# A change to a kernel

A Trainium2 kernel in raw Bass. Each change is traced through the code before it is run; then its result is given, and at the end why.

## The inputs

From the reference program:

~~~python
kernel_name = 'mk_gnn_preln_d4_gnn_r32_426ea2'
~~~

The reference program's inputs, by name, type and shape:

~~~text
x: float32 [3125, 128]
src: int32 [50000]
dst: int32 [50000]
edge_attr_64: float32 [50000, 64]
L0_gnn_W: float32 [128, 128]
L0_gnn_b: float32 [128]
L0_gnn_gamma: float32 [128]
L0_gnn_beta: float32 [128]
L1_gnn_Wq: float32 [128, 128]
L1_gnn_bq: float32 [128]
L1_gnn_Wk: float32 [128, 128]
L1_gnn_bk: float32 [128]
L1_gnn_Wv: float32 [128, 128]
L1_gnn_bv: float32 [128]
L1_gnn_We: float32 [64, 128]
L1_gnn_Wskip: float32 [128, 128]
L1_gnn_bskip: float32 [128]
L1_gnn_g1: float32 [128]
L1_gnn_b1: float32 [128]
L1_gnn_g2: float32 [128]
L1_gnn_b2: float32 [128]
L1_gnn_Wf1: float32 [128, 512]
L1_gnn_bf1: float32 [512]
L1_gnn_Wf2: float32 [512, 128]
L1_gnn_bf2: float32 [128]
L2_gnn_fc1_w: float32 [384, 128]
L2_gnn_attn_l1: float32 [3, 128]
L2_gnn_attn_r1: float32 [3, 128]
L2_gnn_res1_w: float32 [384, 128]
L2_gnn_bias1: float32 [3, 128]
L2_gnn_fc2_w: float32 [128, 384]
L2_gnn_attn_l2: float32 [1, 128]
L2_gnn_attn_r2: float32 [1, 128]
L2_gnn_res2_w: float32 [128, 384]
L2_gnn_bias2: float32 [1, 128]
L3_gnn_Wl0: float32 [128, 128]
L3_gnn_Wr0: float32 [128, 128]
L3_gnn_b0: float32 [128]
L3_gnn_g0: float32 [128]
L3_gnn_be0: float32 [128]
L3_gnn_rm0: float32 [128]
L3_gnn_rv0: float32 [128]
L3_gnn_Wl1: float32 [128, 128]
L3_gnn_Wr1: float32 [128, 128]
L3_gnn_b1: float32 [128]
L3_gnn_g1: float32 [128]
L3_gnn_be1: float32 [128]
L3_gnn_rm1: float32 [128]
L3_gnn_rv1: float32 [128]
~~~

## The kernel

This version passes the check below. Parts that the changes do not touch are left out, as marked.

~~~python
from contextlib import ExitStack
import concourse.bass as bass
import numpy as np
from concourse import mybir
F32 = mybir.dt.float32
BF16 = mybir.dt.bfloat16
I32 = mybir.dt.int32
ALU = mybir.AluOpType
ACT = mybir.ActivationFunctionType
AX_X = mybir.AxisListType.X
P = 128
N, E, D, ED = 3125, 50000, 128, 64
NT = -(-N // P)
NP = NT * P
TURN = 4
TURNS = [(t, min(t + TURN, NT)) for t in range(0, NT, TURN)]
NJ = len(TURNS)
GC = 4
NG = -(-E // (P * GC))
CH = NG * GC
EP = CH * P
QA = 4
CQ = CH // QA
H1, C1 = 8, 16
H2 = 3
FF = 4 * D
BIG = 1.0e30
EPS = 1e-5
BANK = 512
# ... lines 30 to 32 left out
DG = 4
NGRP = -(-N // DG)
STEPS = CH + NGRP - 2
HALF = NGRP // 2
KEYS = NT * DG
BATCH = 8
NB = -(-STEPS // BATCH)
PER = P // BATCH
NC = -(-STEPS // P)
LAST = P // DG
UNITS = (NC - 1) * DG + 1
assert STEPS - (NC - 1) * P <= LAST and NB * BATCH - (NC - 1) * P <= LAST
SPAN = [(max(0, c * P - (CH - 2)), min(NGRP, (c + 1) * P)) for c in range(NC)]
# ... lines 46 to 52 left out
PIECES = NT // HI
# ... lines 54 to 63 stand in the diff
assert NG % 2 == 0 and CH % QA == 0 and CQ <= P
# ... lines 65 to 68 left out
        self.sem = sem
        self.base = {p: n * i for i, p in enumerate(passes)}
    def at(self, p, i, back=0):
        return self.base[p] + i - back + 1
# ... lines 73 to 75 left out
        self.base, self.total = {}, [0] * len(sems)
# ... lines 77 to 82 left out
    def at(self, p, g, before=0):
        return (g // self.ring + 1 - before) * self.each + self.base[p][g % self.ring]
class Steps:
    def __init__(self, names, base, turns=1):
        assert len(set(names)) == len(names), names
        self.base, self.n = base, len(names)
        self.index = {name: i for i, name in enumerate(names)}
        self.end = base + turns * self.n
    def at(self, name, turn=0):
        return self.base + self.index[name] + turn * self.n
# ... lines 93 to 98 left out
class Order:
    def __init__(self, sem):
        self.sem, self.n, self.place, self.seq = sem, 0, {}, {}
    def lay(self, stage, *names, apart=()):
        self.seq[stage] = []
# ... lines 104 to 110 left out
    def at(self, stage, name, j=NJ - 1):
        return self.place[stage, name, j]
def in_turns(order, stage, **steps):
    assert set(steps) == {name for name, _ in order.seq[stage]}, (stage, set(steps))
    for name, j in order.seq[stage]:
        steps[name](j)
def gnn_stack_kernel(nc, out, x, src, dst, edge_attr_64, **w):
    ctx = ExitStack()
    with ctx:
        def sb(name, shape, dt=F32):
            return ctx.enter_context(nc.sbuf_tensor(name, shape, dt))
        def sem(name):
            return ctx.enter_context(nc.semaphore(name))
# ... lines 124 to 139 left out
        ident = sb("ident", [P, P])
# ... lines 141 to 145 left out
        src_i = sb("src_i", [P, CH], I32)
# ... lines 147 to 149 left out
        first_i = sb("first_i", [CQ, QA], I32)
# ... lines 151 to 158 stand in the diff
        tot = sb("tot", [P, NT])
# ... lines 160 to 191 left out
        h_sb = sb("h_sb", [P, NT, D])
# ... lines 193 to 202 left out
        step_f = sb("step_f", [P, 3, NC])
        grp_row = sb("grp_row", [P, max(b - a for a, b in SPAN)])
        er_all = {"gat1": sb("er_all1", [P, NT, H2]), "gat2": sb("er_all2", [P, NT, 2])}
        def carve(t, items, start=0):
# ... lines 207 to 215 left out
        arena = sb("arena", [P, 29476])
        agg, scratch = arena[:, 0:10264], arena[:, 10264:21096]
        def place(at, parts, *dims):
            n = int(np.prod(dims))
            letters = "abcd"[:len(dims)]
            return arena[0:parts, at:at + n].rearrange(f"p ({' '.join(letters)}) -> p {' '.join(letters)}",
                                                       **dict(zip(letters, dims)))
# ... lines 223 to 264 left out
        xs0 = carve(arena, {"xs": (P, (NT, XW), BF16)}, adj_v)["xs"]
        vrow_at = adj_v + NT * XW // 2
        hn = carve(arena, {"hn": (P, (NT, D), F32)}, vrow_at)["hn"]
# ... lines 268 to 272 left out
        es, ed, key_i, lo_s = (early_steps[k] for k in ("es", "ed", "key_i", "lo_s"))
# ... lines 274 to 279 left out
        iota_rep, lo_t, key_t, hot_e, hot_k, dst_row = (
# ... lines 281 to 287 stand in the diff
        ring = carve(arena, {"ring": (P, (RING, HI * DG * P), BF16)}, ring_at)["ring"]
# ... lines 289 to 298 left out
        sel_of = {"gcn": sel_early, "sage1": sel_late, "sage2": sel_late}
# ... lines 300 to 309 stand in the diff
        logit = sb("logit", [P, 2, PB * H1])
# ... lines 311 to 316 left out
        by_node = carve(scratch, {k: (P, (NP,), F32) for k in ("nodes", "held", "run")})
        nodes, held, run = (by_node[k] for k in ("nodes", "held", "run"))
        ps = ctx.enter_context(nc.psum_tensor("ps", [P, 8 * BANK], F32))
        def bank(b, n=1):
            return ps[:, b * BANK:(b + n) * BANK]
        s_setup = sem("s_setup")
        s_load = sem("s_load")
# ... lines 324 to 332 stand in the diff
        wp = tuple(WEIGHTED)
        rows_in = RingSignal([sem(f"rows_in{i}") for i in range(RB)], wp, GC)
        starts_in = RingSignal([sem(f"starts_in{i}") for i in range(4)], ("attn",))
        attr_in = RingSignal([sem(f"attr_in{i}") for i in range(4)], ("attn",))
# ... lines 337 to 346 left out
        key_math = sem("key_math")
        step_keys = sem("step_keys")
        keys_ps = sem("keys_ps")
        keys_t = sem("keys_t")
# ... lines 351 to 381 left out
        col_ps, col_ex, col_done, col_back, col_out = (sem(f"col_{k}") for k in ("ps", "ex", "done", "back", "out"))
        s_fill = sem("s_fill")
        FILLS = 16 * 4
        ZERO_PARTS = 28
        ZEROS = 16 * (ZERO_PARTS + 1 + 1)
        s_sort_dve, s_sort_pool, s_sort_dma = sem("s_sort_dve"), sem("s_sort_pool"), sem("s_sort_dma")
        s_gather = sem("s_gather")
# ... lines 389 to 396 stand in the diff
                  ("bnb", 2), ("agb", 2), ("tab", 4), ("skp", 4), ("rsb", 2), ("nmb", 2))
# ... lines 398 to 429 left out
        def own_chain(name, names):
            return Steps(names, 0), sem(name)
# ... lines 432 to 438 stand in the diff
        in_c, s_in = own_chain("s_in", ["ps", "by_dl", "tiny", "read", "cum_ps", "tot", "cum", "max", "scan", "ex", "last"])
# ... lines 440 to 448 left out
        def bc(ap, shape):
            return ap.to_broadcast(shape)
        def tiles(ap, j):
            return ap[:, TURNS[j][0]:TURNS[j][1], :]
        def count(j):
            return TURNS[j][1] - TURNS[j][0]
        def part(ap, t):
            return ap[:, t * P:(t + 1) * P]
        def split_of(j, s):
            return xs0[:, TURNS[j][0]:TURNS[j][1], s * D:(s + 1) * D]
        def nodes_of(ap, j):
            return ap[..., TURNS[j][0] * P:TURNS[j][1] * P]
        def agg_of(p):
            return agg[:, 0:NT * width(p)].rearrange("p (t c) -> p t c", t=NT)
# ... lines 463 to 483 left out
        def _(sp):
            loads = [0]
            def load(dst_ap, src_ap):
                sp.dma_start(dst_ap, src_ap).then_inc(s_load, 16)
                loads[0] += 16
# ... lines 489 to 491 left out
            def edges(o, n):
                sp.dma_start(o, n).then_inc(s_edge_r, 16)
# ... lines 494 to 496 left out
            edges(dst_r[:, 0:3, :], by_row(dst[0:3 * CQ * P], 3))
# ... lines 498 to 503 stand in the diff
            listed(esrc[0:E].rearrange("(a n) -> a n", a=16), src.rearrange("(a n) -> a n", a=16))
# ... lines 505 to 524 left out
            def fill(o, i):
# ... lines 526 to 533 left out
            weights = [(t[:, :], w[k].rearrange("(a n) -> a n", a=1).to_broadcast([P, D]))
# ... lines 535 to 568 left out
            def zeros(t, parts, at, wide):
                n = EP * t.shape[1] // P // parts
                flat = t[0:EP, :].rearrange("(b p e) c -> b p (e c)", b=parts, p=P)
                sp.dma_start(flat[at].rearrange("p (a n) -> p a n", n=wide),
                             zrow[:, 0:wide].rearrange("p (a n) -> p a n", a=1).to_broadcast([P, n // wide, wide]))\
                  .then_inc(s_zero, 16)
            sp.wait_ge(step_idx, 1)
            sp.wait_ge(s_edges, EDGES)
# ... lines 577 to 596 stand in the diff
                store_adj(kept)
# ... lines 598 to 662 left out
                store_row(node_rows(row_tab["attn"], j), tiles(tab_gcn, j)[:, :, D:3 * D])
            edge_pass("attn")
            for j in range(NJ):
                sp.wait_ge(dve_o.sem, dve_o.at("attn", "el", j))
                store_row(node_rows(row_tab["gat1"], j), tiles(tab_attn, j))
                store_row(node_rows(er_tab["gat1"], j), tiles(er_all["gat1"], j))
# ... lines 669 to 671 left out
                store_row(node_rows(row_tab["gat2"], j), tiles(tab_gat1, j))
                store_row(node_rows(er_tab["gat2"], j), tiles(er_all["gat2"], j))
# ... lines 674 to 684 left out
            for j in range(NJ):
                t0, t1 = TURNS[j]
# ... lines 687 to 694 left out
        def _(pool):
# ... lines 696 to 701 left out
# ... lines 702 to 708 stand in the diff
            g.iota(node_i[:, :], pattern=[[P, NT]], base=0, channel_multiplier=1)
# ... lines 710 to 716 left out
# ... lines 717 to 724 stand in the diff
            unsorted_pool = pool.value_load(unsorted_i[0:1, 0:1], min_val=0, max_val=EP)
            with pool.If(unsorted_pool > 0):
# ... lines 727 to 732 stand in the diff
# ... lines 733 to 735 left out
                g.iota(run[:, :].bitcast(I32), pattern=[[1, NP]], base=0, channel_multiplier=0).then_inc(s_sort_pool, 1)
# ... lines 737 to 766 left out
            pool.wait_ge(s_edges, EDGES)
            pool.wait_ge(step_idx, 1)
            for ch in range(NC):
# ... lines 770 to 772 left out
# ... lines 773 to 780 stand in the diff
                return bc(row.rearrange("p (a c) -> p a c", a=1), [P, count(j), D])
# ... lines 782 to 788 left out
                def step(j):
                    pool.wait_ge(act_o.sem, act_o.at(stage, after, j))
                    gt(tiles(y, j), tiles(y, j), fb(row, j), ALU.mult).then_inc(pool_o.sem, 1)
                return step
            def shift_rows(stage, y, after, row):
                def step(j):
                    pool.wait_ge(pool_o.sem, pool_o.at(stage, after, j))
                    gt(tiles(y, j), tiles(y, j), fb(row, j), ALU.add).then_inc(pool_o.sem, 1)
# ... lines 797 to 806 left out
                    pool.wait_ge(dve_o.sem, dve_o.at("attn", "el", j - 2))
# ... lines 808 to 838 left out
                pool.wait_ge(dve_o.sem, dve_o.at("attn", "el", j))
# ... lines 840 to 846 left out
        def _(act):
            a = nc.scalar
            def copy(o, i):
                return a.activation(o, i, ACT.Copy)
# ... lines 851 to 854 left out
            act.dma_start(dst_r[0:FULL - 3 * CQ, 3, :], by_blocks(dst[3 * CQ * P:FULL * P])).then_inc(s_edge_r, 16)
            act.dma_start(prev_r[0:FULL - 3 * CQ, 3, :], by_blocks(dst[3 * CQ * P - 1:FULL * P - 1])).then_inc(s_edge_r, 16)
# ... lines 857 to 870 stand in the diff
            act.wait_ge(s_steps, chains["prep"].at("cast"))
# ... lines 872 to 874 left out
            i.then_inc(s_ln, 1)
            act.wait_ge(s_ln, ln_c.at("neg"))
            a.activation(less, total, ACT.Copy, scale=-1.0 / D).then_inc(s_ln, 1)
# ... lines 878 to 893 left out
            with nc.allow_non_contiguous_dma(reason="the break that opens the next block"):
                act.dma_start(breaks[0:CQ - 1, P:P + 1], brk_r[1:CQ, 0, 0:1]).then_inc(s_brk, 16)
# ... lines 896 to 898 left out
            act.wait_ge(s_ln, ln_c.at("h"))
            for t in range(NT):
                i = a.activation(h_sb[:, t, :], x_sb[:, t, :], ACT.Relu, scale=rs[:, 1, t:t + 1], bias=nm[:, 1, t:t + 1])
# ... lines 902 to 916 stand in the diff
                ch, at = b // PER, b % PER * BATCH
# ... lines 918 to 925 left out
# ... lines 926 to 933 stand in the diff
                    a.activation(bn_a[:, :, :], bn_a[:, :, :], ACT.Sqrt).then_inc(s_bn, 1)
            act.wait_ge(adj_out[0], 16 * (NC // 2))
            def pick(i):
                for dl in range(DG):
                    act.wait_ge(picked, i * 2 * DG + dl + 1)
                    copy(agg_t[:, dl:HALF * DG:DG], bank(dl)[:, 0:HALF]).then_inc(agg_done, 1)
# ... lines 940 to 1008 left out
                def step(j):
                    t0, t1 = TURNS[j]
                    act.wait_ge(dve_o.sem, dve_o.at(stage, after, j))
                    a.activation(sd[:, k, t0:t1], mv[:, k, t0:t1, 1], ACT.Sqrt, bias=eps_c[:, :]).then_inc(act_o.sem, 1)
                return step
            def normed(stage, k, after, x_in, y_out, func):
                def step(j):
                    act.wait_ge(dve_o.sem, dve_o.at(stage, after, j))
                    for t in range(*TURNS[j]):
                        i = a.activation(y_out[:, t, :], x_in[:, t, :], func, scale=rs[:, k, t:t + 1], bias=nm[:, k, t:t + 1])
                    i.then_inc(act_o.sem, 1)
                return step
            def turned(stage, after, o, b):
                def step(j):
                    act.wait_ge(pe_o.sem, pe_o.at(stage, after, j))
                    copy(o(j), bank(b(j))[:, 0:count(j) * P]).then_inc(act_o.sem, 1)
# ... lines 1025 to 1044 left out
                def step(j):
                    act.wait_ge(pe_o.sem, pe_o.at("attn", f"f{o}", j))
                    a.activation(nodes_of(hid[:, o, :], j), bank(1 + o)[:, 0:count(j) * P], ACT.Gelu, bias=b_f1[:, o:o + 1])\
                        .then_inc(act_o.sem, 1)
# ... lines 1049 to 1058 left out
                act.wait_ge(pe_o.sem, pe_o.at("gat1", "tr", j))
# ... lines 1060 to 1063 left out
                    act.wait_ge(pe_o.sem, pe_o.at("gat1", "lin", j))
                    if j >= 2:
                        act.wait_ge(dve_o.sem, dve_o.at("gat1", "elu", j - 2))
# ... lines 1067 to 1074 left out
                act.wait_ge(act_o.sem, act_o.at("gat1", "neg", j))
# ... lines 1076 to 1080 left out
                def step(j):
                    act.wait_ge(after_eng.sem, after_eng.at(stage, after, j))
                    copy(xs1[:, TURNS[j][0]:TURNS[j][1], 0, :], tiles(h_sb, j)).then_inc(act_o.sem, 1)
                return step
            def middle(stage):
                def step(j):
                    act.wait_ge(dve_o.sem, dve_o.at(stage, "r1", j))
                    copy(xs1[:, TURNS[j][0]:TURNS[j][1], 1, :], tiles(part2, j)).then_inc(act_o.sem, 1)
# ... lines 1089 to 1092 left out
                def step(j):
                    act.wait_ge(pe_o.sem, pe_o.at(stage, "la", j))
                    for k, t in enumerate(range(*TURNS[j])):
                        i = a.activation(h_sb[:, t, :], part(bank(6), k), ACT.Copy, scale=cnt_r[:, t:t + 1])
                    i.then_inc(act_o.sem, 1)
# ... lines 1098 to 1106 left out
        def _(pe):
            mm = nc.tensor.matmul
# ... lines 1109 to 1147 left out
            for turn in range(HTURNS):
# ... lines 1149 to 1177 stand in the diff
                    lhs = adj[:, ch % 2, t * DG + dl, :] if ch < NC - 1 else adj_end[:, t * P:(t + 1) * P]
                    i = mm(bank(4 + n % 4)[:, 0:3 * D + 1], lhs, xs0[:, t, 0:3 * D + 1], start=t == 0, stop=t == NT - 1)
                i.then_inc(spmm_done, 1)
            pe.wait_ge(keys_t, 2)
            for b in range(NB):
# ... lines 1183 to 1185 left out
                for e in range(BATCH):
# ... lines 1187 to 1194 stand in the diff
                    if a0 < a1:
                        off = SPAN_AT[ch] - SPAN[ch][0]
                        g0 = half * HALF
                        i = mm(bank(2 + half)[0:DG, a0 - g0:a1 - g0], vdeg[:, ch, :], sel_b[:, off + a0:off + a1],
                               start=ch == DEG_FROM[half], stop=ch == DEG_TO[half], skip_group_check=True)
# ... lines 1200 to 1206 stand in the diff
                    pe.wait_ge(v_done, DEG_LATE * DG)
# ... lines 1208 to 1210 left out
            pe.wait_ge(v_done, UNITS)
# ... lines 1212 to 1256 left out
                        pe.wait_ge(dve_o.sem, dve_o.at(stage, "r2", (t1 - 1) // TURN))
# ... lines 1258 to 1388 left out
                def step(j):
                    after(j)
                    free(j)
                    for k, t in enumerate(range(*TURNS[j])):
                        i = nc.tensor.transpose(part(bank(b(j)), k), src[:, t, :], ident[:, :])
                    i.then_inc(pe_o.sem, 1)
# ... lines 1395 to 1424 left out
                def step(j):
                    of_act("attn", "yc")(j)
                    of_act("attn", f"g{o}", 1)(j)
                    mm(bank(1 + o)[:, 0:count(j) * P], w_f1[:, o * P:(o + 1) * P], nodes_of(yt_attn, j), start=True, stop=True)\
                        .then_inc(pe_o.sem, 1)
# ... lines 1430 to 1454 left out
                        i = nc.tensor.transpose(part(bank(h), k), agg_of("gat1")[:, t, h * D:(h + 1) * D], ident[:, :])
# ... lines 1456 to 1479 left out
                    def step(j):
                        after(j)
                        freed(j)
                        for k, t in enumerate(range(*TURNS[j])):
                            m = mm(part(bank(b), k), lhs(j, k, t), rhs, start=True, stop=True)
                        m.then_inc(pe_o.sem, 1)
# ... lines 1486 to 1492 left out
        def _(dve):
# ... lines 1494 to 1517 left out
            with dve.If(unsorted_dve > 0):
# ... lines 1519 to 1552 left out
                ts(rank_i[:, 1, :], rank[:, :], float(P), None, ALU.add).then_inc(s_sort_dve, 1)
                dve.wait_ge(s_sort_dve, 3 * CH + 6)
                ts(rank_i[:, 2, :], rank_i[:, 0, :], P - 1, None, ALU.bitwise_xor).then_inc(s_sort_dve, 1)
                dve.wait_ge(s_sort_dve, 3 * CH + 7)
# ... lines 1557 to 1562 stand in the diff
            v.tensor_copy(dst_f[:, :], ps[:, BANK:BANK + CH]).then_inc(s_steps, 1)
# ... lines 1564 to 1571 stand in the diff
            ts(val_i[:, :], val_i[:, :], 2, None, ALU.logical_shift_right).then_inc(step_cmp, 1)
# ... lines 1573 to 1584 left out
            v.tensor_copy(lo_f[:, :], part_i[:, 0, :]).then_inc(s_bits, 1)
            v.tensor_copy(hi_f[:, :], part_i[:, 1, :]).then_inc(s_bits, 1)
            tt(brk_r[:, :, :], dst_r[:, :, :], prev_r[:, :, :], ALU.not_equal).then_inc(s_bits, 1)
            dve.wait_ge(s_bits, bits_c.at("brk2"))
            ts(brk_r[:, :, :], brk_r[:, :, :], -BIG, None, ALU.mult).then_inc(s_bits, 1)
            def hot(turn):
                slot, at = turn % 2, turn * WIDE
# ... lines 1592 to 1598 stand in the diff
                           ALU.is_equal)
                i.then_inc(s_hot, 1)
            dve.wait_ge(s_bits, bits_c.at("brk"))
            for turn in range(HTURNS):
                hot(turn)
                if turn == HTURNS // 2:
                    dve.wait_ge(s_ln, ln_c.at("rs"))
                    v.reciprocal(rs[:, 1, :], sd[:, 1, :]).then_inc(s_ln, 1)
# ... lines 1607 to 1654 stand in the diff
            bn_pick = lambda s, i: rows[f"L3_gnn_{s}{i}"][:, :] if isinstance(s, str) else s[:, i, :]
            def bn_step(name):
                if name == "var":
                    dve.wait_ge(s_load, LOADED)
                    ts(b1c[:, 1, :], b1c[:, 0, :], -1.0, None, ALU.mult)
                    for i in range(2):
                        last = ts(bn_a[:, i, :], rows[f"L3_gnn_rv{i}"][:, :], EPS, None, ALU.add)
                else:
                    dve.wait_ge(s_bn, bn_c.at(name))
                    if name == "rs":
                        last = v.reciprocal(bn_a[:, :, :], bn_a[:, :, :])
                    else:
                        o, x0, y0, op = {"a": (bn_a, bn_a, "g", ALU.mult), "b1": (bn_b, "b", "rm", ALU.subtract),
                                         "b2": (bn_b, bn_b, bn_a, ALU.mult), "b3": (bn_b, bn_b, "be", ALU.add)}[name]
# ... lines 1669 to 1681 stand in the diff
# ... lines 1682 to 1686 left out
                tt(hot_k[:, b % 3, :, :], iota_rep[:, 0:KEYS, :],
                   bc(key.rearrange("p (a s) -> p a s", a=1), [P, KEYS, BATCH]), ALU.is_equal).then_inc(hot_done, 1)
            def same(g):
                r = g % UNROLL
                dve.wait_ge(dst_row_in.of(r), dst_row_in.at("gcn", g))
                if g >= UNROLL:
                    dve.wait_ge(same_out.of(r), same_out.at("gcn", g, 1))
                tt(same_b[:, r, :, :], dst_row[:, r, :, ::-1],
                   bc(dst_i[:, g * GC:(g + 1) * GC].rearrange("p (k c) -> p k c", c=1), [P, GC, P]), ALU.is_equal)\
                    .then_inc(same_done.sem, 1)
# ... lines 1697 to 1723 left out
            def pick(i):
# ... lines 1725 to 1748 stand in the diff
            dve.wait_ge(built, NB)
# ... lines 1750 to 1950 left out
                def step(j):
                    dve.wait_ge(dve_o.sem, dve_o.at(stage, after, j))
                    for t in range(*TURNS[j]):
                        i = v.bn_stats(bn[:, k, t, :], x_in[:, t, :])
                    i.then_inc(dve_o.sem, 1)
                return step
            def joined(stage, k, after):
                def step(j):
                    dve.wait_ge(dve_o.sem, dve_o.at(stage, after, j))
                    for t in range(*TURNS[j]):
                        i = v.bn_aggr(mv[:, k, t, :], bn[:, k, t, :])
                    i.then_inc(dve_o.sem, 1)
                return step
            def inverse(stage, k, after):
                def step(j):
                    t0, t1 = TURNS[j]
                    dve.wait_ge(act_o.sem, act_o.at(stage, after, j))
                    v.reciprocal(rs[:, k, t0:t1], sd[:, k, t0:t1]).then_inc(dve_o.sem, 1)
                return step
            def offset(stage, k, after):
                def step(j):
                    t0, t1 = TURNS[j]
                    dve.wait_ge(dve_o.sem, dve_o.at(stage, after, j))
                    stt(nm[:, k, t0:t1], mv[:, k, t0:t1, 0], -1.0, rs[:, k, t0:t1], ALU.mult, ALU.mult).then_inc(dve_o.sem, 1)
                return step
            def by_turn(after_eng, stage, after, o, a_in, b_in, op):
                def step(j):
                    dve.wait_ge(after_eng.sem, after_eng.at(stage, after, j))
                    tt(o(j), a_in(j), b_in(j), op).then_inc(dve_o.sem, 1)
# ... lines 1980 to 2021 left out
                    o = tiles(y_attn, j).rearrange("p k (h c) -> p k h c", h=heads) if p == "attn" else n
# ... lines 2023 to 2026 left out
                dve.wait_ge(pe_o.sem, pe_o.at("attn", "elr", j))
                el_v = bank(7)[:, 0:count(j) * 2 * H2].rearrange("p (k l h) -> p k l h", l=2, h=H2)
                v.tensor_copy(tiles(tab_attn, j)[:, :, D:D + H2], el_v[:, :, 0, :])
                v.tensor_copy(tiles(er_all["gat1"], j), el_v[:, :, 1, :]).then_inc(dve_o.sem, 1)
# ... lines 2031 to 2044 left out
                dve.wait_ge(act_o.sem, act_o.at("gat1", "ex", j))
# ... lines 2046 to 2053 left out
                    v.tensor_copy(er_all["gat2"][:, t, :], f[:, D:D + 2])
# ... lines 2055 to 2059 left out
                def step(j):
                    dve.wait_ge(act_o.sem, act_o.at(stage, after, j))
                    tt(tiles(part2, j), tiles(h_sb, j), xs1[:, TURNS[j][0]:TURNS[j][1], 0, :], ALU.subtract)\
                        .then_inc(dve_o.sem, 1)
                return step
            def split2(stage):
                def step(j):
                    x_j = xs1[:, TURNS[j][0]:TURNS[j][1], :, :]
                    dve.wait_ge(act_o.sem, act_o.at(stage, "mid", j))
                    tt(x_j[:, :, 2, :], tiles(part2, j), x_j[:, :, 1, :], ALU.subtract).then_inc(dve_o.sem, 1)
                return step
            in_turns(dve_o, "gat2", **weighted("gat2"),
                     yr=by_turn(dve_o, "gat2", "num", lambda j: tiles(agg_of("gat2"), j)[:, :, 0:D],
                                lambda j: tiles(agg_of("gat2"), j)[:, :, 0:D], on(h_sb), ALU.add),
                     xad=by_turn(dve_o, "gat2", "yr", on(x_sb), lambda j: tiles(agg_of("gat2"), j)[:, :, 0:D], on(x_sb), ALU.add),
# ... lines 2075 to 2119 left out
~~~

## The check

Each version is built for the chip and then run in the instruction-level simulator with its race detector on. The run must end, and the outputs must be finite and agree with the reference within bounds. A version can fail by a data race, a semaphore race, a deadlock, NaN or inf, wrong values, a read of memory that it has not written, or a refusal by the build. The simulator fills memory that was never written with NaN and refuses most reads of bytes that still belong to an earlier tile.

## Change 1, to the kernel above

~~~diff
--- before.py
+++ after.py
@@ -54,10 +54,14 @@
 XW = 3 * D + 2
 FULL = E // P
 WIDE = 2 * BATCH
-LOW = P // 2
 HTURNS = -(-CH // WIDE)
 DEG_LATE = NC - 2
 RING = 9
+SAME0 = 20
+SOON = 2
+LATE_AT = 5
+def groups_by(b):
+    return max(0, b - SAME0) * NG // (NB - SAME0)
 PIECE = [(c, t, t + HI) for c in range(NC - 1) for t in range(0, NT, HI)] + [(NC - 1, 0, 13), (NC - 1, 13, NT)]
 NPIECE = len(PIECE)
 LANDED = [max(i for i, q in enumerate(PIECE) if q[0] == c) + 1 for c in range(NC)]
@@ -151,8 +155,6 @@
         span_m = sb("span_m", [H1, 4, CH])
         spread = sb("spread", [H1, P])
         deg = sb("deg", [P, 2, NT])
-        halves = sb("halves", [LOW, P + LOW])
-        by_low = sb("by_low", [LOW, 2 * NT])
         vdeg = sb("vdeg", [P, NC, DG], BF16)
         norm = sb("norm", [P, 2, NT])
         cnt_r = sb("cnt_r", [P, NT])
@@ -281,7 +283,7 @@
             work[k] for k in ("iota_rep", "lo_t", "key_t", "hot_e", "hot_k", "dst_row"))
         block_i = dst_row[:, 0, :, :].rearrange("p k e -> p (k e)")[:, 0:CH]
         hist_at = work_at + P * BATCH // 2 + NC * P
-        hists = carve(arena, {"hot_lo": (P, (2, LOW, WIDE), BF16), "hot_hi": (P, (2, 2 * NT, WIDE), BF16)}, hist_at)
+        hists = carve(arena, {"hot_lo": (P, (2, P, WIDE), BF16), "hot_hi": (P, (2, NT, WIDE), BF16)}, hist_at)
         hot_lo, hot_hi = hists["hot_lo"], hists["hot_hi"]
         agg_t = carve(arena, {"agg_t": (P, (NP,), F32)})["agg_t"]
         ring_at = 25 * (D + 1) + 7
@@ -300,10 +302,11 @@
         xs_of = {"gcn": xs0, "sage1": xs1, "sage2": xs1}
         prep = carve(agg, {k: (CQ, (QA, P), dt) for k, dt in (("src_r", I32), ("dst_r", I32), ("prev_r", I32),
                                                               ("src_rf", F32), ("dst_rf", F32), ("brk_r", F32))}
-                     | {"dst_fl": (H1, (2, CH), F32), "part_i": (P, (2, CH), I32),
+                     | {"part_i": (P, (2, CH), I32),
                         "lo_f": (P, (CH,), BF16), "hi_f": (P, (CH,), BF16), "raw": (P, (16, D), F32)})
         src_r, dst_r, prev_r, src_rf, dst_rf, brk_r = (prep[k] for k in ("src_r", "dst_r", "prev_r", "src_rf", "dst_rf", "brk_r"))
-        dst_fl, part_i, lo_f, hi_f = (prep[k] for k in ("dst_fl", "part_i", "lo_f", "hi_f"))
+        part_i, lo_f, hi_f = (prep[k] for k in ("part_i", "lo_f", "hi_f"))
+        dst_fl = place(7100, H1, 2, CH)
         raw = prep["raw"]
         same_b = sb("same_b", [P, UNROLL, GC, P], BF16)
         z_b = sb("z_b", [P, GC, H2])
@@ -324,9 +327,10 @@
         s_store = sem("s_store")
         s_steps = sem("s_steps")
         s_edge_r, s_edges, s_x, s_wt, s_brk = (sem(f"s_{k}") for k in ("edge_r", "edges", "x", "wt", "brk"))
-        EDGE_R, EDGES, X_IN, WTS, BRKS = 16 * 11, 16 * 7, 16 * 2, 16 * 12, 16 * 4
+        EDGE_R, SRC_R, EDGES, X_IN, WTS, BRKS = 16 * 8, 16 * 3, 16 * 7, 16 * 2, 16 * 12, 16 * 4
         LOADED = 16 * (20 + 3 + 10 + 3)
-        s_small = sem("s_small")
+        s_small, s_src = sem("s_small"), sem("s_src")
+        key_late = sem("key_late")
         s_ends = sem("s_ends")
         s_hot = sem("s_hot")
         s_hist = sem("s_hist")
@@ -389,8 +393,9 @@
         agg_in = [sem(f"agg_in{j}") for j in range(NJ)]
         feat_in, feat_out = sem("feat_in"), sem("feat_out")
         pe_o, act_o, dve_o, pool_o = (Order(sem(f"node_{e}")) for e in ("pe", "act", "dve", "pool"))
+        pool_o.lay("n0", ("hn", 0), ("r1", 1))
         act_o.lay("n0", ("hi", 0), ("mid", 1))
-        dve_o.lay("n0", ("hn", 0), ("r1", 1), ("r2", 2))
+        dve_o.lay("n0", ("r2", 0))
         pe_o.lay("gcn", ("lin", 0), ("tr", 3), ("qkv", 3))
         act_o.lay("gcn", ("scl", 0), ("sda", 1), ("apa", 1), ("hc", 3), ("sdb", 2), ("apb", 2))
         dve_o.lay("gcn", ("yb", 1), ("bna", 1), ("aga", 1), ("rel", 2), ("xad", 2), ("rsa", 1), ("nma", 1),
@@ -432,7 +437,7 @@
         sort_c, s_sort = own_chain("s_sort", ["in", "hist", "pre", "pre_sb", "tot", "rank"])
         bits_c, s_bits = own_chain("s_bits", ["and", "lo", "hi", "brk", "brk2"])
         ln_c, s_ln = own_chain("s_ln", ["sum", "neg", "sq", "sd", "rs", "nm", "h"])
-        out_c, s_out = own_chain("s_out", ["read", "join", "max", "sqrt", "recip"])
+        out_c, s_out = own_chain("s_out", ["read", "max", "sqrt", "recip"])
         bnd_c, s_bnd = own_chain("s_bnd", ["ps", "sb", "link", "cont"])
         wt_c, s_wts = own_chain("s_wts", ["ps", "sb"])
         bn_c, s_bn = own_chain("s_bn", ["var", "sd", "rs", "a", "b1", "b2", "b3"])
@@ -498,6 +503,7 @@
             edges(prev_r[:, 1:3, :], by_row(dst[CQ * P - 1:3 * CQ * P - 1], 2))
             edges(prev_r[1:CQ, 0, :], row_of_blocks(dst[P - 1:CQ * P - 1]))
             edges(prev_r[0:1, 0, 1:P], dst[0:P - 1].rearrange("(t e) -> t e", t=1))
+            sp.wait_ge(s_edge_r, EDGE_R)
             def listed(o, i):
                 sp.dma_start(o, i).then_inc(s_edges, 16)
             listed(edst[P:P + E].rearrange("(a n) -> a n", a=16), dst.rearrange("(a n) -> a n", a=16))
@@ -577,20 +583,20 @@
             sp.wait_ge(s_steps, chains["prep"].end)
             for g in range(UNROLL):
                 load_dst_row(g)
+            with nc.allow_non_contiguous_dma(reason="biases as columns"):
+                for o, i in weights:
+                    load(o, i)
             kept = 0
             for g in range(NG):
                 store_same(g)
                 if g + UNROLL < NG:
                     load_dst_row(g + UNROLL)
-                if g < len(weights):
-                    with nc.allow_non_contiguous_dma(reason="biases as columns"):
-                        load(*weights[g])
-                elif g % 2 == 0 and g // 2 - 18 < ZERO_PARTS:
-                    zeros(starts["attn"], ZERO_PARTS, g // 2 - 18, 256)
-                elif g in (93, 95):
-                    p = ("gat1", "gat2")[(g - 93) // 2]
+                if g >= 10 and g % 2 == 0 and g // 2 - 5 < ZERO_PARTS:
+                    zeros(starts["attn"], ZERO_PARTS, g // 2 - 5, 256)
+                elif g in (71, 73):
+                    p = ("gat1", "gat2")[(g - 71) // 2]
                     zeros(starts[p], 1, 0, 392)
-                if kept < NC - 1 and g == ((kept + 1) * PER + 3) * 2 // 3:
+                if kept < NC - 1 and g == groups_by((kept + 1) * PER + 3):
                     store_adj(kept)
                     kept += 1
             while kept < NC:
@@ -702,7 +708,6 @@
             g.memset(deg[:, :, :], 0.0)
             g.memset(ntmp[:, 8, :], -BIG)
             g.memset(upper[:, :], 1.0)
-            g.memset(halves[:, :], 0.0)
             g.memset(eps_c[:, :], EPS)
             g.memset(pad_i[:, 0:1], -1)
             g.memset(pad_i[:, 1:2], NP - 1).then_inc(s_setup, 1)
@@ -717,8 +722,6 @@
             pool.wait_ge(s_steps, c.at("pads"))
             g.affine_select(out=ident[:, :], in_=ident[:, :], compare_op=ALU.not_equal, fill=1.0, base=0,
                             pattern=[[-1, P]], channel_multiplier=1)
-            g.affine_select(out=halves[:, :], in_=halves[:, :], compare_op=ALU.not_equal, fill=1.0, base=LOW,
-                            pattern=[[-1, P + LOW]], channel_multiplier=1)
             g.affine_select(out=upper[:, :], in_=upper[:, :], compare_op=ALU.is_ge, fill=0.0, base=0,
                             pattern=[[1, P]], channel_multiplier=-1).then_inc(s_steps, 1)
             pool.wait_ge(s_steps, c.at("sort_pool"))
@@ -727,6 +730,7 @@
                 pool.wait_ge(s_fill, FILLS)
                 pool.wait_ge(s_edges, EDGES)
                 pool.wait_ge(s_edge_r, EDGE_R)
+                pool.wait_ge(s_src, SRC_R)
                 full = E // P * P
                 pool.dma_start(attr_given[0:E, :], edge_attr_64).then_inc(s_sort_dma, 16)
                 pool.dma_start(attr_given[E:E + P, :], zrow[:, 0:ED]).then_inc(s_sort_dma, 16)
@@ -773,8 +777,20 @@
                 g.indirect_dma_start(out=ed[:, ch, :], out_offset=None, in_=edst.rearrange("(b e) -> b e", e=P),
                                      in_offset=bass.IndirectOffsetOnAxis(ap=step_i[:, 2, ch:ch + 1], axis=0))\
                  .then_inc(step_edges, 16)
-            g.memset(xs0[:, :, 3 * D:XW], 1.0).then_inc(s_small, 1)
+            g.memset(xs0[:, :, 3 * D:XW], 1.0)
             gt = g.tensor_tensor
+            def by_node(j):
+                if j == 0:
+                    pool.wait_ge(s_ln, ln_c.end)
+                    pool.wait_ge(s_out, out_c.end)
+                    pool.wait_ge(keys_ps, 4)
+                t0, t1 = TURNS[j]
+                gt(tiles(hn, j), tiles(h_sb, j),
+                   bc(norm[:, 0, t0:t1].rearrange("p (k c) -> p k c", c=1), [P, count(j), D]), ALU.mult).then_inc(pool_o.sem, 1)
+            def rest(j):
+                pool.wait_ge(act_o.sem, act_o.at("n0", "hi", j))
+                gt(tiles(hn, j), tiles(hn, j), split_of(j, 0), ALU.subtract).then_inc(pool_o.sem, 1)
+            in_turns(pool_o, "n0", hn=by_node, r1=rest)
             pool.wait_ge(s_load, LOADED)
             pool.wait_ge(s_zero, ZEROS)
             def fb(row, j):
@@ -857,14 +873,14 @@
             act.dma_start(dst_r[FULL - 3 * CQ:FULL - 3 * CQ + 1, 3, 0:tail], one_row(dst[FULL * P:E])).then_inc(s_edge_r, 16)
             act.dma_start(prev_r[FULL - 3 * CQ:FULL - 3 * CQ + 1, 3, 0:tail + 1], one_row(dst[FULL * P - 1:E]))\
                .then_inc(s_edge_r, 16)
-            act.dma_start(src_r[:, 0:3, :], src[0:3 * CQ * P].rearrange("(a t e) -> t a e", a=3, e=P)).then_inc(s_edge_r, 16)
+            act.wait_ge(s_edge_r, EDGE_R)
+            act.dma_start(src_r[:, 0:3, :], src[0:3 * CQ * P].rearrange("(a t e) -> t a e", a=3, e=P)).then_inc(s_src, 16)
             act.dma_start(src_r[0:FULL - 3 * CQ, 3, :], src[3 * CQ * P:FULL * P].rearrange("(t e) -> t e", e=P))\
-               .then_inc(s_edge_r, 16)
+               .then_inc(s_src, 16)
             act.dma_start(src_r[FULL - 3 * CQ:FULL - 3 * CQ + 1, 3, 0:tail], src[FULL * P:E].rearrange("(t e) -> t e", t=1))\
-               .then_inc(s_edge_r, 16)
+               .then_inc(s_src, 16)
             full = N // P * P
             act.wait_ge(s_setup, 1)
-            act.wait_ge(s_edge_r, EDGE_R)
             act.dma_start(x_sb[:, 0:NT - 1, :], x[0:full, :].rearrange("(t p) n -> p t n", p=P)).then_inc(s_x, 16)
             act.dma_start(x_sb[0:N - full, NT - 1, :], x[full:N, :]).then_inc(s_x, 16)
             act.wait_ge(s_x, X_IN)
@@ -902,15 +918,17 @@
             i.then_inc(s_ln, 1)
             act.wait_ge(s_out, out_c.at("sqrt"))
             a.activation(norm[:, 0, :], norm[:, 0, :], ACT.Sqrt).then_inc(s_out, 1)
-            act.wait_ge(keys_ps, 1)
-            copy(lo_t[:, :, :].rearrange("p c s -> p (c s)"), ps[:, 0:NC * P]).then_inc(keys_t, 1)
-            act.wait_ge(keys_ps, 2)
-            copy(key_t[:, :, :].rearrange("p c s -> p (c s)"), ps[:, 3 * BANK:3 * BANK + NC * P]).then_inc(keys_t, 1)
+            def keys_copied(c0, c1, lo_bank, key_bank):
+                for k, (tile, b) in enumerate(((lo_t, lo_bank), (key_t, key_bank))):
+                    act.wait_ge(keys_ps, (1 if c0 == 0 else 3) + k)
+                    copy(tile[:, c0:c1, :].rearrange("p c s -> p (c s)"), ps[:, b * BANK:b * BANK + (c1 - c0) * P])\
+                        .then_inc(keys_t, 1)
+            keys_copied(0, SOON, 0, 1)
             def hi(j):
-                act.wait_ge(dve_o.sem, dve_o.at("n0", "hn", j))
+                act.wait_ge(pool_o.sem, pool_o.at("n0", "hn", j))
                 copy(split_of(j, 0), tiles(hn, j)).then_inc(act_o.sem, 1)
             def mid(j):
-                act.wait_ge(dve_o.sem, dve_o.at("n0", "r1", j))
+                act.wait_ge(pool_o.sem, pool_o.at("n0", "r1", j))
                 copy(split_of(j, 1), tiles(hn, j)).then_inc(act_o.sem, 1)
             act.wait_ge(s_brk, BRKS)
             for b in range(NB):
@@ -926,8 +944,10 @@
                 copy(o.rearrange("p k (s e) -> p k s e", s=2),
                      bank(b % 2 * 2, 2).rearrange("p (s c) -> p s c", s=2)[:, :, 0:BATCH // 2 * KEYS]
                      .rearrange("p s (e k) -> p k s e", k=KEYS)).then_inc(adj_done, 1)
-                if b < len(act_o.seq["n0"]):
-                    step, j = act_o.seq["n0"][b]
+                if b == LATE_AT:
+                    keys_copied(SOON, NC, 4, 6)
+                if 0 <= b - LATE_AT - 1 < len(act_o.seq["n0"]):
+                    step, j = act_o.seq["n0"][b - LATE_AT - 1]
                     (hi if step == "hi" else mid)(j)
                 if b == NB // 2:
                     act.wait_ge(s_bn, bn_c.at("sd"))
@@ -1149,29 +1169,24 @@
                 slot, n = turn % 2, min(WIDE, CH - turn * WIDE)
                 pe.wait_ge(s_hot, turn + 1)
                 for k in range(n):
-                    i = mm(bank(7)[0:LOW, 0:2 * NT], hot_lo[:, slot, :, k], hot_hi[:, slot, :, k],
+                    i = mm(bank(7)[:, 0:NT], hot_lo[:, slot, :, k], hot_hi[:, slot, :, k],
                            start=turn == 0 and k == 0, stop=turn == HTURNS - 1 and k == n - 1, skip_group_check=True)
                 i.then_inc(s_hist, 1)
-            pe.wait_ge(s_out, out_c.at("join"))
-            for half in range(2):
-                i = mm(bank(6)[:, 448:448 + NT], halves[:, (1 - half) * LOW:(1 - half) * LOW + P], by_low[:, half:2 * NT:2],
-                       start=half == 0, stop=half == 1)
-            i.then_inc(s_out, 1)
             pe.wait_ge(s_wts, wt_c.end)
             pe.wait_ge(step_keys, 1)
-            for ch in range(NC):
-                i = nc.tensor.transpose(ps[:, ch * P:(ch + 1) * P], lo_s[:, ch, :], ident[:, :])
-            i.then_inc(keys_ps, 1)
-            for ch in range(NC):
-                i = nc.tensor.transpose(ps[:, 3 * BANK + ch * P:3 * BANK + (ch + 1) * P], key_i[:, ch, :].bitcast(F32),
-                                        ident[:, :])
-            i.then_inc(keys_ps, 1)
+            def keys_of(c0, c1, lo_bank, key_bank):
+                for tile, b in ((lo_s, lo_bank), (key_i, key_bank)):
+                    for ch in range(c0, c1):
+                        at = b * BANK + (ch - c0) * P
+                        i = nc.tensor.transpose(ps[:, at:at + P], tile[:, ch, :].bitcast(F32) if tile is key_i else tile[:, ch, :],
+                                                ident[:, :])
+                    i.then_inc(keys_ps, 1)
+            keys_of(0, SOON, 0, 1)
             def spmm(ch, dl):
                 n = ch * DG + dl
                 pe.wait_ge(adj_done, min(NB, (ch + 1) * PER))
                 if n == 0:
                     pe.wait_ge(dve_o.sem, dve_o.at("n0", "r2"))
-                    pe.wait_ge(s_small, 2)
                 if n >= 4:
                     pe.wait_ge(v_done, n - 3)
                 for t in range(NT):
@@ -1187,8 +1202,13 @@
                     at = (b % 2 * 2 + e // 4) * BANK + e % 4 * KEYS
                     i = mm(ps[:, at:at + KEYS], hot_e[:, b % 3, :, e], hot_k[:, b % 3, :, e], start=True, stop=True)
                 i.then_inc(built, 1)
-                if b >= PER and b % 4 == 3:
-                    spmm(b // PER - 1, b % PER // 4)
+                if b == LATE_AT:
+                    pe.wait_ge(step_keys, 2)
+                    keys_of(SOON, NC, 4, 6)
+                if b >= PER + 5 and b % 4 == 1:
+                    if b == PER + 5:
+                        pe.wait_ge(keys_t, 4)
+                    spmm((b - PER - 5) // PER, (b - PER - 5) % PER // 4)
             def degrees(ch):
                 for half in range(2):
                     a0, a1 = max(SPAN[ch][0], half * HALF), min(SPAN[ch][1], (half + 1) * HALF)
@@ -1200,7 +1220,7 @@
                 return i
             DEG_FROM = [min(c for c in range(NC) if SPAN[c][0] < (h + 1) * HALF and SPAN[c][1] > h * HALF) for h in range(2)]
             DEG_TO = [max(c for c in range(NC) if SPAN[c][0] < (h + 1) * HALF and SPAN[c][1] > h * HALF) for h in range(2)]
-            for n in range((NB // PER - 1) * DG + NB % PER // 4, UNITS):
+            for n in range((NB - PER - 2) // 4, UNITS):
                 if n == UNITS - 1:
                     pe.wait_ge(sel_done, 1)
                     pe.wait_ge(adj_done, NB)
@@ -1557,6 +1577,7 @@
                 dve.sem_inc(s_sort, 1)
             dve.sem_inc(s_steps, 1)
             dve.wait_ge(s_steps, c.at("cast"))
+            dve.wait_ge(s_src, SRC_R)
             v.tensor_copy(src_rf[:, :, ::-1], src_r[:, :, :])
             v.tensor_copy(dst_rf[:, :, ::-1], dst_r[:, :, :]).then_inc(s_steps, 1)
             dve.wait_ge(s_steps, c.at("cols_i"))
@@ -1564,8 +1585,8 @@
             v.tensor_copy(src_i[:, :], ps[:, 0:CH])
             v.tensor_copy(dst_i[:, :], ps[:, BANK:BANK + CH]).then_inc(s_small, 1)
             dve.wait_ge(s_small, 1)
-            ts(part_i[:, 0, :], src_i[:, :], LOW - 1, None, ALU.bitwise_and)
-            ts(part_i[:, 1, :], src_i[:, :], 6, None, ALU.logical_shift_right).then_inc(s_bits, 1)
+            ts(part_i[:, 0, :], src_i[:, :], P - 1, None, ALU.bitwise_and)
+            ts(part_i[:, 1, :], src_i[:, :], 7, None, ALU.logical_shift_right).then_inc(s_bits, 1)
             dve.wait_ge(last_ps, 1)
             v.tensor_copy(val_i[:, :], ps[:, 2 * BANK:2 * BANK + CH]).then_inc(step_cmp, 1)
             dve.wait_ge(step_cmp, 1)
@@ -1592,7 +1613,7 @@
                 r = min(WIDE, CH - at) // BATCH
                 if turn >= 2:
                     dve.wait_ge(s_hist, turn - 1)
-                for o, parts, k in ((hot_lo, LOW, lo_f), (hot_hi, 2 * NT, hi_f)):
+                for o, parts, k in ((hot_lo, P, lo_f), (hot_hi, NT, hi_f)):
                     i = tt(o[:, slot, :, 0:r * BATCH].rearrange("p i (a k) -> p i a k", a=r),
                            bc(iota_rep[:, 0:parts, :].rearrange("p i (a k) -> p i a k", a=1), [P, parts, r, BATCH]),
                            bc(k[:, at:at + r * BATCH].rearrange("p (i a k) -> p i a k", i=1, a=r), [P, parts, r, BATCH]),
@@ -1607,48 +1628,42 @@
                     dve.wait_ge(s_ln, ln_c.at("nm"))
                     tt(nm[:, 1, :], nm[:, 0, :], rs[:, 1, :], ALU.mult).then_inc(s_ln, 1)
             dve.wait_ge(s_hist, HTURNS)
-            v.tensor_copy(by_low[:, :], bank(7)[0:LOW, 0:2 * NT]).then_inc(s_out, 1)
+            v.tensor_copy(deg[:, 0, :], bank(7)[:, 0:NT]).then_inc(s_out, 1)
+            dve.wait_ge(s_out, out_c.at("max"))
+            ts(norm[:, 0, :], deg[:, 0, :], 1.0, None, ALU.max).then_inc(s_out, 1)
+            def key_steps(c0, c1, done, last):
+                def at(t):
+                    return t[:, c0:c1, :]
+                def first():
+                    ts(at(lo_s).bitcast(I32), at(es), P - 1, None, ALU.bitwise_and)
+                    ts(at(key_i), at(es), 7, 2, ALU.logical_shift_right, ALU.logical_shift_left).then_inc(done, 1)
+                def second():
+                    dve.wait_ge(done, 1)
+                    v.tensor_copy(at(lo_s), at(lo_s).bitcast(I32))
+                    ts(at(es), at(ed), DG - 1, None, ALU.bitwise_and).then_inc(done, 1)
+                def third():
+                    dve.wait_ge(done, 2)
+                    tt(at(key_i), at(key_i), at(es), ALU.bitwise_or)
+                    ts(at(ed), at(ed), 2, None, ALU.logical_shift_right).then_inc(done, 1)
+                def fourth():
+                    dve.wait_ge(done, 3)
+                    tt(at(es).bitcast(F32), at(ed),
+                       bc(step_f[:, 2, c0:c1].rearrange("p (c a) -> p c a", a=1), [P, c1 - c0, P]), ALU.not_equal).then_inc(done, 1)
+                def fifth():
+                    dve.wait_ge(done, 4)
+                    stt(at(key_i).bitcast(F32), at(es).bitcast(F32), 512.0, at(key_i), ALU.mult, ALU.add).then_inc(last, 1)
+                return first, second, third, fourth, fifth
             dve.wait_ge(step_edges, 16 * 2 * NC)
-            ts(lo_s[:, :, :].bitcast(I32), es[:, :, :], P - 1, None, ALU.bitwise_and)
-            dve.wait_ge(s_out, out_c.at("max"))
-            ts(norm[:, 0, :], bank(6)[:, 448:448 + NT], 1.0, None, ALU.max).then_inc(s_out, 1)
-            ts(key_i[:, :, :], es[:, :, :], 7, 2, ALU.logical_shift_right, ALU.logical_shift_left).then_inc(key_math, 1)
-            dve.wait_ge(key_math, 1)
-            v.tensor_copy(lo_s[:, :, :], lo_s[:, :, :].bitcast(I32))
-            ts(es[:, :, :], ed[:, :, :], DG - 1, None, ALU.bitwise_and).then_inc(key_math, 1)
-            dve.wait_ge(key_math, 2)
-            tt(key_i[:, :, :], key_i[:, :, :], es[:, :, :], ALU.bitwise_or)
-            ts(ed[:, :, :], ed[:, :, :], 2, None, ALU.logical_shift_right).then_inc(key_math, 1)
-            dve.wait_ge(key_math, 3)
-            tt(es[:, :, :].bitcast(F32), ed[:, :, :],
-               bc(step_f[:, 2, :].rearrange("p (c a) -> p c a", a=1), [P, NC, P]), ALU.not_equal).then_inc(key_math, 1)
-            dve.wait_ge(key_math, 4)
-            stt(key_i[:, :, :].bitcast(F32), es[:, :, :].bitcast(F32), 512.0, key_i[:, :, :], ALU.mult, ALU.add)\
-                .then_inc(step_keys, 1)
+            for part_of in key_steps(0, SOON, key_math, step_keys):
+                part_of()
             dve.wait_ge(s_out, out_c.at("recip"))
             v.reciprocal(norm[:, 0, :], norm[:, 0, :]).then_inc(s_out, 1)
             dve.wait_ge(s_bnd, bnd_c.at("sb"))
             v.tensor_copy(first_i[:, :], bank(6)[0:CQ, 400:400 + QA])
             v.tensor_copy(dst_fl[:, 0, :], bank(6)[0:H1, 0:CH])
             v.tensor_copy(dst_fl[:, 1, :], bank(7)[0:H1, 64:64 + CH]).then_inc(s_bnd, 1)
-            dve.wait_ge(s_bnd, bnd_c.at("link"))
-            tt(span_m[:, 1, 1:CH], dst_fl[:, 0, 1:CH], dst_fl[:, 1, 0:CH - 1], ALU.is_equal)
-            tt(span_m[:, 0, :], dst_fl[:, 0, :], dst_fl[:, 1, :], ALU.is_equal).then_inc(s_bnd, 1)
-            dve.wait_ge(s_bnd, bnd_c.at("cont"))
-            tt(span_m[:, 0, :], span_m[:, 0, :], span_m[:, 1, :], ALU.mult).then_inc(s_bnd, 1)
             n = lambda i: ntmp[:, i, :]
             ni = lambda i: ntmp_i[:, i, :]
-            def by_node(j):
-                if j == 0:
-                    dve.wait_ge(s_ln, ln_c.end)
-                    dve.wait_ge(s_out, out_c.end)
-                    dve.wait_ge(keys_ps, 2)
-                t0, t1 = TURNS[j]
-                tt(tiles(hn, j), tiles(h_sb, j),
-                   bc(norm[:, 0, t0:t1].rearrange("p (k c) -> p k c", c=1), [P, count(j), D]), ALU.mult).then_inc(dve_o.sem, 1)
-            def rest(j):
-                dve.wait_ge(act_o.sem, act_o.at("n0", "hi", j))
-                tt(tiles(hn, j), tiles(hn, j), split_of(j, 0), ALU.subtract).then_inc(dve_o.sem, 1)
             def lowest(j):
                 dve.wait_ge(act_o.sem, act_o.at("n0", "mid", j))
                 tt(split_of(j, 2), tiles(hn, j), split_of(j, 1), ALU.subtract).then_inc(dve_o.sem, 1)
@@ -1669,13 +1684,28 @@
                         for i in range(2):
                             last = tt(o[:, i, :], bn_pick(x0, i), bn_pick(y0, i), op)
                 last.then_inc(s_bn, 1)
-            split = [({"hn": by_node, "r1": rest, "r2": lowest}[name], j) for name, j in dve_o.seq["n0"]]
-            in_loop = {b: [] for b in range(NB)}
-            for k, step in enumerate(split[2:]):
-                in_loop[2 + k * 16 // (len(split) - 2)].append(step)
-            in_loop[NB // 2 - 4].append((bn_step, "var"))
+            def spans(k):
+                if k == 0:
+                    dve.wait_ge(s_bnd, bnd_c.at("link"))
+                    tt(span_m[:, 1, 1:CH], dst_fl[:, 0, 1:CH], dst_fl[:, 1, 0:CH - 1], ALU.is_equal)
+                    tt(span_m[:, 0, :], dst_fl[:, 0, :], dst_fl[:, 1, :], ALU.is_equal).then_inc(s_bnd, 1)
+                    dve.wait_ge(s_bnd, bnd_c.at("cont"))
+                    tt(span_m[:, 0, :], span_m[:, 0, :], span_m[:, 1, :], ALU.mult).then_inc(s_bnd, 1)
+                else:
+                    dve.wait_ge(s_bnd, bnd_c.end)
+                    ts(span_m[:, 2:4, :], span_m[:, 0:2, :], -1.0, BIG, ALU.add, ALU.mult)
+                    v.tensor_copy(spread[:, :].rearrange("h (g c) -> h g c", c=C1),
+                                  bc(ident[0:H1, 0:H1].rearrange("h (g c) -> h g c", c=1), [H1, H1, C1]))
+                    for ch in range(NC):
+                        i = ts(step_f[:, 1, ch:ch + 1], step_f[:, 2, ch:ch + 1], float(-SPAN[ch][0]), None, ALU.add)
+                    i.then_inc(key_math, 1)
+            in_loop = {LATE_AT + 4 + 3 * j // 2: (lowest, j) for j in range(NJ)}
+            for k, part_of in enumerate(key_steps(SOON, NC, key_late, step_keys)):
+                in_loop[k] = (lambda part_of: part_of(), part_of)
+            in_loop[LATE_AT], in_loop[LATE_AT + 1] = (spans, 0), (spans, 1)
+            in_loop[NB // 2 - 4] = (bn_step, "var")
             for k, name in enumerate(("rs", "a", "b1", "b2", "b3")):
-                in_loop[NB // 2 + 4 + 2 * k].append((bn_step, name))
+                in_loop[NB // 2 + 4 + 2 * k] = (bn_step, name)
             def hot_steps(b):
                 if b >= 3:
                     dve.wait_ge(built, b - 2)
@@ -1725,24 +1755,18 @@
                 for dl in range(DG):
                     dve.wait_ge(picked, i * 2 * DG + DG + dl + 1)
                     v.tensor_copy(agg_t[:, HALF * DG + dl:NGRP * DG:DG], bank(4 + dl)[:, 0:HALF]).then_inc(agg_done, 1)
-            dve.wait_ge(s_bnd, bnd_c.end)
-            ts(span_m[:, 2:4, :], span_m[:, 0:2, :], -1.0, BIG, ALU.add, ALU.mult)
-            v.tensor_copy(spread[:, :].rearrange("h (g c) -> h g c", c=C1),
-                          bc(ident[0:H1, 0:H1].rearrange("h (g c) -> h g c", c=1), [H1, H1, C1]))
-            for ch in range(NC):
-                i = ts(step_f[:, 1, ch:ch + 1], step_f[:, 2, ch:ch + 1], float(-SPAN[ch][0]), None, ALU.add)
-            i.then_inc(key_math, 1)
-            for step, k in split[0:2]:
-                step(k)
             dve.wait_ge(keys_t, 2)
             done = 0
             for b in range(NB):
+                if b == SOON * PER:
+                    dve.wait_ge(keys_t, 4)
                 hot_steps(b)
-                for step, k in in_loop[b]:
+                if b in in_loop:
+                    step, k = in_loop[b]
                     step(k)
-                if b % 3 != 2:
-                    same(b // 3 * 2 + b % 3)
-                if b >= PER + 5 and b % 4 == 1:
+                for g in range(groups_by(b), groups_by(b + 1)):
+                    same(g)
+                if b >= PER + 7 and b % 4 == 3:
                     v_row(done)
                     done += 1
             dve.wait_ge(key_math, 5)
~~~

### Trace

1. Hunks in order.
- Constants: `LOW` goes; `SAME0`, `SOON`, `LATE_AT`, `groups_by` come.
- `halves`, `by_low` removed; `hot_lo` becomes (2, P, WIDE), `hot_hi` (2, NT, WIDE).
- `dst_fl` leaves the `prep` carve for `place(7100, H1, 2, CH)`.
- `EDGE_R` 16·11 → 16·8; new `SRC_R`, `s_src`, `key_late`.
- "n0": `hn`, `r1` move to `pool_o`; `out_c` loses "join".
- SP: waits on `s_edge_r`; weights loaded before the group loop; `zeros`, `store_adj` retimed.
- Pool: memset of `xs0` loses its `s_small` increment; gains `by_node`, `rest`.
- ACT: `src_r` loads on `s_src`; `keys_copied` in two parts (banks 0/1, then 4/6); hi/mid delayed.
- PE: histogram in `bank(7)[:, 0:NT]`; `keys_of` in two parts; `spmm` retimed, `s_small` wait dropped.
- DVE: bit split at 7, `deg` copy, `key_steps`, `spans`, dict `in_loop`, `same` and `v_row` retimed.

2. Constants: NT=25, NJ=7, NG=98, CH=392, NGRP=782, STEPS=1172, NB=147, PER=16, NC=10, UNITS=37, KEYS=100, HTURNS=25.

3. Counts. `s_edge_r`: 11 DMAs less 3 gives 8, and `s_src` gets 3. `out_c`: read 0, max 1, sqrt 2, recip 3, end 4. DVE's copy gives 1, the max gives 2, ACT waits 2 and gives 3, DVE waits 3 and gives 4, Pool waits 4. `step_keys` reaches 2 at DVE b=4; `keys_ps` and `keys_t` reach 4. `key_math`: 4 from the early `key_steps`, the fifth from `spans(1)` at b=6, so `wait_ge(key_math, 5)` is met. Every count agrees.

4. Histogram. src & 127 picks the partition, src >> 7 ≤ 24 the column; out is [128, 25], node t·128+p at (p, t), matching `deg[:, 0, :]`. Size per partition: was 2·114·16·2 = 7296 B, now 2·153·16·2 = 9792 B. The lines placing `work_at` are left out. The copy follows `wait_ge(s_hist, HTURNS)`, and the `max` follows a wait on `s_out` 1.

5. `in_loop` keys: 0–4 `key_steps`, 5–6 `spans`, `lowest` at 9, 10, 12, 13, 15, 16, 18, bn at 69, 77, 79, 81, 83, 85. No key is overwritten. `groups_by(147)` = 127·98//127 = 98, so all groups run. `spmm` at b=21, 25, …, 145 is 32 units; the tail starts at (147−18)//4 = 32. `v_row` at b=23, …, 143 is 31; the tail loop is left out. `zeros` g=10…64 gives parts 0–27, plus g=71, 73: 30 DMAs, equal to `ZEROS`.

6. Is there a wait cycle? PE b=5 needs `step_keys` 2 (DVE b=4, which needs `built` 2). ACT b=5 needs `keys_ps` 3, 4 from PE b=5. Pool `hn` needs `keys_ps` 4. ACT runs 14 n0 steps at b=6…19. DVE `lowest(0)` at b=9 waits mid(0), about ACT b=8; `lowest(6)` at b=18 waits mid(6), at most ACT b=19, which needs `built` 20, hence `hot_steps(19)`, which DVE issues after `lowest(6)` at b=18. The position of mid(6) therefore decides. With `("hi", 0), ("mid", 1)` and 14 entries, mid(6) is last in any layout where mid lags hi: index 13, b = 13+5+1 = 19. ACT's copy at b=19 precedes `mid(6)` in its loop body and reads `bank(b % 2 * 2, 2)` built by PE at b=19. The wait at the head of ACT's body is left out, but PE's `built` for b=19 is the only producer of those bytes. PE's b=19 matmuls read `hot_k[:, b % 3]`, whose producer is DVE `hot_steps(19)` with `then_inc(hot_done, 1)`.

7. The key for j=6 is recomputed: `LATE_AT + 4 + 3 * j // 2` = 9 + 18//2 = 18. So DVE runs `hot_steps(18)`, then `lowest(6)` with `dve.wait_ge(act_o.sem, act_o.at("n0", "mid", 6))`. DVE cannot reach `hot_steps(19)` before mid(6). mid(6) comes after ACT's b=19 copy, which needs PE batch 19, which needs `hot_steps(19)`. The cycle closes if mid(6) is index 13.

8. Can the layout place mid(6) earlier? `lay` lines 104–110 are left out. `act_o.seq["n0"]` holds 7 hi and 7 mid, indexed 0…13, and the loop runs one entry per b. For mid(6) to be off the last place, a hi would have to be last. mid(j) waits Pool `r1`(j), which waits ACT hi(j), so hi(6) must precede mid(6). With lag 1 the order by turn is hi0 | hi1, mid0 | … | hi6, mid5 | mid6, and turn 7 holds only mid6. The earlier entries: mid(j) sits at index 2j+2 or 2j+1, so at b = 2j+8 or 2j+7.
- j=0: ACT b ≤ 8, DVE waits at 9: met.
- j=1: ACT b ≤ 10, DVE at 10, after `hot_steps(10)`: met.
- j=2: ACT b ≤ 12, DVE at 12: met.
- j=3: ACT b=13 or 14, DVE at 13: blocks if 14.
- j=4: ACT b=15 or 16, DVE at 15: blocks if 16.
- j=5: ACT b=17 or 18, DVE at 16: blocks under either order, since batch 17 needs `hot_steps(17)`.
The stall therefore comes at b=13 or at the latest b=16, on every schedule. In the passing code ACT ran entry b at batch b, six batches earlier.

9. Does PE run ahead of DVE? `hot_e`/`hot_k` have 3 slots, written by DVE for batch b and read by PE for batch b; DVE's `wait_ge(built, b - 2)` only lets DVE lead. PE cannot build batch 17 without DVE's batch 17, so nothing breaks the cycle.

10. Accesses before the stall. Early `keys_of` writes banks 0 and 1; ACT reads them and PE waits `keys_t` 2 before batch 0. Late `keys_of` writes banks 4–5 and 6–7 (8·128 columns each). DVE read banks 6 and 7 for `first_i`/`dst_fl` before its loop; `step_keys` 2 is incremented by a later DVE instruction at b=4, with waits between; the Trainium skill's page "TensorE: Matmul & The Clock Gate" lists the DVE queue as strict FIFO. `dst_fl` at arena 7100…7884 lies in `agg`, read at b=5; what else overlaps there is left out. `hn` overlays the step tiles and waits `keys_ps` 4, which follows the last key step.

11. The dropped `s_small` wait: the ones column of `xs0` is now covered by Pool's later increments via ACT and DVE to `r2`. The skill's "GPSIMD Engine Reference" says each core serves its own partitions in turn; `spmm` at b=21 is beyond the stall in any case.

12. Weighing. Races in the new arena placement of `dst_fl` or the larger `hot_lo` are possible but rest on unseen lines. The cycle DVE `lowest` → ACT mid → PE `built` → DVE `hot_steps` follows from printed indices on every schedule, by b=16. The forecast is a deadlock.

Verdict before the run: it deadlocks (chance of passing: 4 in 100).

### Result

The version deadlocked.

~~~text
DeadlockException: Deadlock detected!
simulate(): machine quiescent with 31 timeline(s) still parked — deadlock:
  core 0 I-12432: parked on SemWait { wait: SyncWait { sync_type: semaphore, id: 158, ant_name: Some("hot_done"), wait_mode: sem_ge_imm, wait_value: Some(15), wait_reg: None }, receive_overhead_ns: 12 }
  core 0 I-126: parked on SemWait { wait: SyncWait { sync_type: semaphore, id: 149, ant_name: Some("same_done"), wait_mode: sem_ge_imm, wait_value: Some(1), wait_reg: None }, receive_overhead_ns: 0 }
  core 0 I-2347: parked on SemWait { wait: SyncWait { sync_type: semaphore, id: 221, ant_name: Some("node_act"), wait_mode: sem_ge_imm, wait_value: Some(10), wait_reg: None }, receive_overhead_ns: 35 }
  core 0 I-24052: parked on SemWait { wait: SyncWait { sync_type: semaphore, id: 221, ant_name: Some("node_act"), wait_mode: sem_ge_imm, wait_value: Some(9), wait_reg: None }, receive_overhead_ns: 7 }
[cut]
~~~

## Trying a fix

Step 8 found this fault. PE waits `hot_done` 15, so batch 14 was never supplied; `lowest(3)` at b=13 waits `node_act` 9, mid(3), which ACT places at b=14. The 10 is likely Pool's wait for hi(5). Keys must advance two batches per turn, as the 14 ACT entries do.

~~~diff
--- before.py
+++ after.py
@@ -1700,5 +1700,5 @@
                         i = ts(step_f[:, 1, ch:ch + 1], step_f[:, 2, ch:ch + 1], float(-SPAN[ch][0]), None, ALU.add)
                     i.then_inc(key_math, 1)
-            in_loop = {LATE_AT + 4 + 3 * j // 2: (lowest, j) for j in range(NJ)}
+            in_loop = {LATE_AT + 4 + 2 * j: (lowest, j) for j in range(NJ)}
             for k, part_of in enumerate(key_steps(SOON, NC, key_late, step_keys)):
                 in_loop[k] = (lambda part_of: part_of(), part_of)
~~~

The keys become 9, 11, 13, 15, 17, 19, 21, while the mids come by ACT batches 8, 10, 12, 14, 16, 18, 19, so every wait has its batch built. No key collides with 0 to 6 or 69. PE first needs all of `r2` at b=21, after batch 21 is built, and `v_row` starts at 23. The main risk is a later race, in the unseen arena placements or the retimed `spmm`, that the stall hid. Chance of passing: 80 in 100.

The patched version passed the check.

The pass confirms that spreading `lowest` over batches 9 to 21 ends the stall; the patched version was not run on a chip. It cures the cycle, adds no wait and keeps the change. It gives up the earlier places: `lowest(6)` moves from 18 to 21, where PE's first `spmm` waits for it. "Keys must advance two batches per turn" is too strong: mid(6) comes one batch after mid(5). The mid batches rest on the unseen `lay`.

## Why change 1 failed

The rule comes from the code: `lowest(j)` may wait only on a mid that ACT runs at a batch no later than its own, because DVE has then issued every `hot_steps` that ACT's batch needs. ACT runs entry k at batch k+6, and each turn from hi(1) to hi(6) adds two entries, while `3 * j // 2` adds one and a half batches per turn. Before the change, `act_o.seq["n0"][b]` put mid(3) at batch 8, six batches earlier, and that lead protected the waits.

A chip would hang too (not run): the Trainium skill's "Debugging Trainium Hangs" names unsatisfiable semaphore waits as a cause.

The trace in hindsight. Step 8 decided it, setting each `lowest(j)` batch against the batch of mid(j). Steps 6 and 7 followed j=6, a real cycle that is never reached. Step 6's "The position of mid(6) therefore decides" is false: the stall comes at an earlier j wherever mid(6) stands.

The values in the message settle step 8's doubt "blocks if 14": the stall is at b=13, j=3.

Steps 6, 8 and 9 rested on left-out lines: ACT's and PE's loop-head waits, `lay`, and the writer of `hot_e`. Step 10's "`hn` overlays the step tiles" was a guess.

The patched version keeps the `dst_fl` placement, the larger `hot_lo` and the dropped `s_small` wait; the simulator reported no race there, and a chip was not run.

To carry over. When steps of a cross-engine chain are spread over the trips of a pipelined loop by a separate formula on each engine, tabulate for every j the producer's trip and the waiter's trip. A waiter placed ahead of work that the producer's trip needs before its producing step closes a cycle.
